# A change to a kernel

A Trainium2 kernel in raw Bass. Each change is traced through the code before it is run; then its result is given, and at the end why.

## The inputs

From the reference program:

~~~python
kernel_name = 'mk_flamingo_gated_d4_seqx_r8_8ba167'
~~~

The reference program's inputs, by name, type and shape:

~~~text
x: float32 [8, 100, 128]
ctx_1024: float32 [8, 1444, 128]
mask_1x1xSxS2_ik0: int32 [1, 1, 100, 1444]
mask_BxS2_bf1: bool [8, 1444]
g_xattn: float32 [4]
g_ffn: float32 [4]
L0_xattn_Wq: float32 [128, 128]
L0_xattn_bq: float32 [128]
L0_xattn_Wk: float32 [128, 128]
L0_xattn_bk: float32 [128]
L0_xattn_Wv: float32 [128, 128]
L0_xattn_bv: float32 [128]
L0_xattn_Wo: float32 [128, 128]
L0_xattn_bo: float32 [128]
L0_ffn_w_router: float32 [128]
L0_ffn_W1: float32 [128, 512]
L0_ffn_b1: float32 [512]
L0_ffn_W2: float32 [512, 128]
L0_ffn_b2: float32 [128]
L1_xattn_Wqkv: float32 [128, 384]
L1_xattn_bqkv: float32 [384]
L1_xattn_Wqkv_aux: float32 [128, 384]
L1_xattn_bqkv_aux: float32 [384]
L1_xattn_Wo: float32 [128, 128]
L1_xattn_bo: float32 [128]
L1_xattn_g: float32 [16]
L1_ffn_slot_init: float32 [64, 128]
L1_ffn_slot_scale: float32 [64, 1]
L1_ffn_w1: float32 [64, 256]
L1_ffn_b1: float32 [64]
L1_ffn_w2: float32 [64, 64]
L1_ffn_b2: float32 [64]
L1_ffn_gru_wih: float32 [384, 128]
L1_ffn_gru_whh: float32 [384, 128]
L1_ffn_gru_bih: float32 [384]
L1_ffn_gru_bhh: float32 [384]
L1_ffn_wv: float32 [128, 128]
L1_ffn_bv: float32 [128]
L1_ffn_wo: float32 [128, 128]
L1_ffn_bo: float32 [128]
L1_ffn_tau: float32 [1]
L2_xattn_ln_x_g: float32 [128]
L2_xattn_ln_x_b: float32 [128]
L2_xattn_ln_l_g: float32 [128]
L2_xattn_ln_l_b: float32 [128]
L2_xattn_qn_g: float32 [64]
L2_xattn_kn_g: float32 [64]
L2_xattn_Wq: float32 [128, 1024]
L2_xattn_Wkv: float32 [128, 2048]
L2_xattn_Wout: float32 [1024, 128]
L2_xattn_bout: float32 [128]
L2_ffn_W_fc: float32 [512, 128]
L2_ffn_ln_w: float32 [512]
L2_ffn_ln_b: float32 [512]
L2_ffn_W_proj: float32 [128, 512]
L3_xattn_Wq: float32 [128, 128]
L3_xattn_bq: float32 [128]
L3_xattn_Wk: float32 [128, 128]
L3_xattn_bk: float32 [128]
L3_xattn_Wv: float32 [128, 128]
L3_xattn_bv: float32 [128]
L3_ffn_uzman_embeddings: float32 [8, 128]
L3_ffn_W1: float32 [8, 128, 512]
L3_ffn_b1: float32 [8, 512]
L3_ffn_W2: float32 [8, 512, 128]
L3_ffn_b2: float32 [8, 128]
L3_ffn_onbellek_durumu: float32 [8]
~~~

## The kernel

This version passes the check below. Parts that the changes do not touch are left out, as marked.

~~~python
from contextlib import ExitStack
import concourse.bass as bass
from concourse import mybir
F32 = mybir.dt.float32
BF16 = mybir.dt.bfloat16
I32 = mybir.dt.int32
U8 = mybir.dt.uint8
ALU = mybir.AluOpType
ACT = mybir.ActivationFunctionType
AX = mybir.AxisListType
B, T, D = 8, 100, 128
H = 16
S2 = 1444
NCH = 12
CK = 121
LAST = S2 - (NCH - 1) * CK
# ... lines 17 to 24 left out
BANK = 512
LN_EPS = 1e-5
OFF = -1e30
GROUP = 4 * T
ROWS = [CK] * (NCH - 1) + [LAST]
FIRST_WEIGHTS = ("q0", "k0", "v0", "o0", "bq0", "bk0", "bv0", "bo0")
PAIR_OF_ONES = 1.0 + 0x3F80 / 2 ** 23
def flamingo(nc, A, out):
    ctx = ExitStack()
    with ctx:
        def sb(name, shape, dt=F32):
            return ctx.enter_context(nc.sbuf_tensor(name, shape, dt))
        sems = {}
        def sem(name):
            if name not in sems:
                sems[name] = ctx.enter_context(nc.semaphore(name))
            return sems[name]
# ... lines 42 to 49 left out
        ident = sb("ident", [128, 128])
        identb = sb("identb", [128, 128], BF16)
        low_rows = sb("low_rows", [32, 1])
        before = sb("before", [T, T])
        ones = sb("ones", [128, 128])
# ... lines 55 to 60 left out
        head_gates = sb("head_gates", [128, 2, H])
        ctxT = sb("ctxT", [D, (NCH + 1) * D])
        ctxk = sb("ctxk", [128, NCH + 1, D])
        M = sb("M", [128, 4 * GROUP])
        arena = sb("arena", [128, 13 * 1600])
        psum = ctx.enter_context(nc.psum_tensor("psum", [128, 8, BANK], F32))
# ... lines 67 to 84 left out
        Vo_w, o = carve(o, [128, NCH * H * 9])
        own_Vo_w, o = carve(o, [128, H * 9])
        P3, o = carve(o, [128, 3, 2 * GROUP])
        summed, o = carve(o, [128, GROUP])
        own_summed, o = carve(o, [128, GROUP])
        shares, o = carve(o, [T, 2, H])
# ... lines 91 to 99 left out
        Vo = Vo_w.rearrange("p (c h d) -> p c h d", c=NCH, h=H)
        own_Vo = own_Vo_w.rearrange("p (h d) -> p h d", h=H)
# ... lines 102 to 114 left out
        mB = sb("mB", [128, 4 * GROUP])
        xkT = sb("xkT", [D, S2 + T])
        qeff = sb("qeff", [D, H, T])
        Psum = sb("Psum", [128, 4 * GROUP])
        own_M = mB[0:T, :]
        kf = Psum[:, 0:S2]
        kr = qeff[:, :, :].rearrange("p h q -> p (h q)")[:, 0:S2]
        qf = Psum[:, 0:BT]
# ... lines 123 to 125 left out
        maski = Psum[:, 0:NCH * T]
# ... lines 127 to 139 left out
        qe3, o = carve(o, [D, BT + T])
        qkv3, o = carve(o, [T, B, 3 * D])
        q3c, o = carve(o, [D, T])
        P1, o = carve(o, [T, S2])
        PT3, o = carve(o, [128, NCH, T])
        AT3, o = carve(o, [D, T])
        y3, o = carve(o, [T, D])
        st3, o = carve(o, [T, 64])
        assert o <= w3a_off(), o
        S_all, _ = carve(0, [128, 13, 4 * GROUP])
        sq = Psum[:, 0:1024]
        stage = ctxT[:, :].rearrange("p (c d) -> p c d", c=NCH + 1)
        scratch = qeff[:, :, :].rearrange("p h q -> p (h q)")[:, 0:NCH * D].rearrange("p (c d) -> p c d", c=NCH)
        qn = xn[:, :, :].rearrange("p b d -> p (b d)")
        qnt = xnT[:, :].rearrange("p (t q) -> p t q", t=8)
        values2 = wideA[:, :, :].rearrange("p b d -> p (b d)")
# ... lines 156 to 161 stand in the diff
        kbias = sb("kbias", [128, B, NCH])
        kbc = sb("kbc", [128, NCH + 1])
        kmask = sb("kmask", [128, B, NCH], U8)
        block = ctx.enter_context(nc.Block())
        def bank(i, parts, cols):
            return psum[0:parts, i, 0:cols]
        def slot(s, parts, cols):
            return psum[0:parts, 2 * s:2 * s + 2, 0:cols]
        def bc(v, shape, at):
            return v.unsqueeze(at).broadcast_to(shape)
        def ternary_hidden(bb):
            if bb < 4:
                return hid[0:T, :, :].rearrange("p a b -> p (a b)")[:, bb * 512:(bb + 1) * 512]
            return (g0, g1, g2, g3)[bb - 4][0:T, :]
        class Ring:
            def __init__(self, name, size, plan):
# ... lines 178 to 197 left out
        class Uses:
            def __init__(self, name, uses, tail):
                self.uses, self.at = uses, {u[0:2]: n for n, u in enumerate(uses)}
# ... lines 201 to 206 left out
            def slot_of(self, *use):
                return self.uses[self.at[use]][2]
            def before_fill(self, pe, b, *use):
                n = self.at[use]
                same = [m for m, u in enumerate(self.uses) if u[2] == self.uses[n][2]]
                earlier = [m for m in same if m < n]
                m, lap = (earlier[-1], b) if earlier else (same[-1], b - 1)
                pe.wait_ge(self.emptied[self.uses[m][3]], self.emptied_count(lap, *self.uses[m][0:2]))
            def full_count(self, b, *use):
                return (b + 1) * self.nfull + self.at[use] + 1
            def emptied_count(self, b, *use):
                n = self.at[use]
                e = self.uses[n][3]
                return (b + 1) * self.per[e] + sum(u[3] == e for u in self.uses[:n + 1])
        def layer2_uses():
            order = [("norm", 0, "act")]
            for c in range(NCH + 1):
                if c < NCH:
                    order.append(("norm", c + 1, "act"))
                order += [("score", 2 * c, "dve"), ("score", 2 * c + 1, "act")]
            order += [("turn", 0, "dve"), ("turn", 1, "dve"), ("row", 0, "dve"), ("shift", 0, "act"), ("shift", 1, "act")]
            tail = [("context", 0, "act"), ("context", 1, "act"), ("query", 0, "dve"), ("turned", 0, "act"),
# ... lines 229 to 236 stand in the diff
        TURN, QUERY = 8, 10
        def attention_order(layer):
            units = [("max", 0, u, "dve") for u in range(2 * NCH)]
            head = []
            if layer == 1:
                head = [("max", 1, 0, "dve"), ("max", 1, 1, "dve")]
                units[16:16] = [("exp", 1, 0, "act"), ("exp", 1, 1, "act")]
                units[8:8] = [("turn", 1, 0, "dve"), ("turn", 1, 1, "dve"), ("row", 1, 0, "dve")]
            return (head + units
                    + [("turn", 0, 0, "dve"), ("turn", 0, 1, "dve"), ("keys", 0, 0, "act"), ("keys", 0, 1, "act"),
                       ("row", 0, 0, "dve"), ("values", 0, 0, "dve"), ("values", 0, 1, "dve")]
                    + [("exp", 0, u, "act") for u in range(2 * NCH)])
        FINISH = [(1, 5, 9), (1, 4, 7, 10)]
        OWN_WEIGHED, OWN_TAKEN = 19, 22
        ORDER = [attention_order(0), attention_order(1)]
# ... lines 252 to 256 left out
        def _(sp):
            sp.dma_start(x[:, :, :], A["x"].rearrange("b t d -> t b d")).then_inc(sem("first_loaded"), 16)
            for tile, name in ((ident, "c_ident"), (identb, "c_identb"), (low_rows, "c_low_rows"),
# ... lines 260 to 267 left out
            sp.dma_start(maski.bitcast(I32).rearrange("p (c q) -> p c q", c=NCH)[0:CK, 0:NCH - 1, :],
                         A["mask0"][0:(NCH - 1) * CK, :].rearrange("(c p) q -> p c q", p=CK)
                         ).then_inc(sem("first_loaded"), 16)
            sp.dma_start(maski.bitcast(I32).rearrange("p (c q) -> p c q", c=NCH)[0:LAST, NCH - 1, :],
                         A["mask0"][(NCH - 1) * CK:S2, :]).then_inc(sem("first_loaded"), 16)
# ... lines 273 to 277 left out
            with nc.allow_non_contiguous_dma(reason="a small mask, keys onto partitions"):
                for bb in range(B):
                    sp.dma_start(kmask[0:CK, bb, 0:NCH - 1],
                                 A["mask2"][bb, 0:(NCH - 1) * CK].rearrange("(c p) -> p c", p=CK)
                                 ).then_inc(sem("later_loaded"), 16)
                    sp.dma_start(kmask[0:LAST, bb, NCH - 1:NCH],
                                 A["mask2"][bb, (NCH - 1) * CK:S2].rearrange("(c p) -> p c", c=1)
                                 ).then_inc(sem("later_loaded"), 16)
            def load_keys(b, ctxk=ctxk):
                sp.dma_start(ctxk[0:CK, 0:NCH - 1, :],
                             A["ctx"][b, 0:(NCH - 1) * CK, :].rearrange("(c p) d -> p c d", p=CK)
                             ).then_inc(sem("ctx_keys_loaded"), 16)
                sp.dma_start(ctxk[0:LAST, NCH - 1, :], A["ctx"][b, (NCH - 1) * CK:S2, :]
                             ).then_inc(sem("ctx_keys_loaded"), 16)
            def stack_keys(layer, b, half):
                k0, k1 = (0, 6 * CK) if half == 0 else (6 * CK, S2)
                for r, part in enumerate(KEY_PART):
                    sp.dma_start(keys_st[16 * r:16 * r + 16, :, k0:k1], kparts[:, part, k0:k1]
                                 ).then_inc(sem(f"a{layer}_keys_stacked_{half}"), 16)
            def stack_queries(first, signal):
                for par in range(2):
                    for r, part in enumerate(QUERY_PART):
                        sp.dma_start(q1[16 * r + 8 * par:16 * r + 8 * par + 8, :, par * T:(par + 1) * T],
                                     qparts[64 * par:64 * par + 64, part, :][:, bass.ds(first, T)]
                                     ).then_inc(sem(signal), 16)
            def stack_own_keys(first, signal):
                for r, part in enumerate(KEY_PART):
                    sp.dma_start(own_keys_st[16 * r:16 * r + 16, :, :], own_kparts[:, part, :][:, bass.ds(first, T)]
# ... lines 306 to 383 left out
        def _(pe):
            def mm(o, l, r, start=True, stop=True, **k):
                return pe.matmul(o, l, r, start=start, stop=stop, skip_group_check=True, **k)
            def turn_xn(n):
                pe.wait_ge(sem("xn_ready"), n + 1)
                n = n if n < 4 else n - 1
                for half in range(2):
                    for i in range(4):
                        m = pe.transpose(bank(half, D, BANK)[:, i * T:(i + 1) * T], xn[:, 4 * half + i, :],
                                         ident[0:T, 0:T])
# ... lines 394 to 399 left out
            def attention(layer):
# ... lines 401 to 409 left out
                for c in range(NCH):
# ... lines 411 to 413 left out
                    m = mm(bank(bk, ROWS[c], BANK)[:, (c % 4) * D:(c % 4 + 1) * D],
                           ctxT[:, c * CK:c * CK + ROWS[c]], wv[:, :])
# ... lines 416 to 418 left out
                def finish(b, k):
# ... lines 420 to 422 left out
                    if k < layer + 1:
                        for j in range(4):
                            m = pe.transpose(bank(7, T, BANK)[:, j * 128:(j + 1) * 128],
                                             (summed, own_summed)[k][:, j * T:(j + 1) * T], ident[:, :])
                    elif k == layer + 1:
                        m = pe.transpose(bank(7, D, T), heads[:, :], ident[0:T, 0:T])
                    else:
                        mm(bank(7, T, D), headsT[:, :], wo[:, :], stop=False)
                        m = mm(bank(7, T, D), ones[0:1, 0:T], bo[0:1, :], start=False)
                    m.then_inc(sem(p + "heads_by_pe"), 1)
                with pe.Fori(0, B) as b:
                    def scores(n, g, u, q):
                        s = n % 3
                        c, hh = u // 2, u % 2
                        r = ROWS[c] if g == 0 else T
                        kst = keys_st if g == 0 else own_keys_st
                        masked = layer == 0
                        if masked:
                            for i in range(2):
                                mm(bank(2 * s + i, r, GROUP), identb[0:r, 0:r],
                                   bc(maskb[0:r, c, :], [r, 4, T], 1), stop=False)
                        for t in range(4):
                            m = mm(bank(2 * s + t // 2, r, GROUP)[:, (t % 2) * 2 * T:(t % 2 + 1) * 2 * T],
                                   kst[0:STACK, 4 * hh + t, c * CK:c * CK + r], q[0:STACK, 4 * hh + t, :],
                                   start=not masked)
                        m.then_inc(ring.full, 1)
                    def weigh(g, w, done):
                        c, hh = w // 2, w % 2
                        r = ROWS[c] if g == 0 else T
# ... lines 452 to 459 left out
                        for par in range(2):
                            for t in range(4):
# ... lines 462 to 464 left out
                                m = mm(psum[32 * t:32 * t + 9, 6 + g, col:col + T],
# ... lines 466 to 470 left out
                    for n, (kind, g, u, _) in enumerate(ORDER[layer]):
# ... lines 472 to 487 left out
                        elif kind == "turn":
                            r = CK if g == 0 else T
                            src = M if g == 0 else own_M
# ... lines 491 to 493 left out
                            for k in range(8):
                                h = 8 * u + k
                                m = pe.transpose(bank(2 * s + k // 4, T, BANK)[:, (k % 4) * CK:(k % 4) * CK + r],
                                                 src[0:r, h * T:(h + 1) * T], ident[0:r, 0:r])
                            m.then_inc(ring.full, 1)
                        elif kind == "row":
                            pe.wait_ge(sem(p + f"max_ready_{g}"), b + 1)
                            pe.transpose(bank(2 * s, 32, T), mx[:, g, :], ident[0:T, 0:T]).then_inc(ring.full, 1)
# ... lines 502 to 508 left out
                        elif kind == "values":
                            for k, c in enumerate(range(8) if u == 0 else range(8, NCH)):
                                m = mm(bank(2 * s + k // 4, ROWS[c], BANK)[:, (k % 4) * D:(k % 4 + 1) * D],
                                       ctxT[:, c * CK:c * CK + ROWS[c]], wv[:, :])
# ... lines 513 to 542 left out
            for bb in range(B):
# ... lines 544 to 546 left out
                m = mm(o, ones[0:1, 0:T], W["f0b2"][0:1, :], start=False)
# ... lines 548 to 559 left out
            mm(bank(2, D, 1), g0[0:NSLOT, 0:D], ones[0:NSLOT, 0:1])
            pe.transpose(bank(3, D, NSLOT), g0[0:NSLOT, 0:D], ident[0:NSLOT, 0:NSLOT]).then_inc(sem("slots_by_pe"), 1)
# ... lines 562 to 580 left out
            mm(bank(1, D, BANK), ones[0:T, :], big1[0:T, 0:B * NSLOT]).then_inc(sem("slots_by_pe"), 1)
            for bb in range(B):
                m = pe.transpose(bank(4 + bb // 4, NSLOT, BANK)[:, (bb % 4) * T:(bb % 4 + 1) * T],
                                 big1[0:T, bb * NSLOT:(bb + 1) * NSLOT], ident[0:T, 0:T])
            m.then_inc(sem("slots_by_pe"), 1)
            pe.wait_ge(sem("slots_by_dve"), STEP["gi_ready"])
            for g, bk in enumerate((2, 3, 6)):
                m = mm(bank(bk, D, BANK), W["f1wih"][:, g * D:(g + 1) * D], g3[:, :])
            m.then_inc(sem("slots_by_pe"), 1)
            pe.wait_ge(sem("slots_by_dve"), STEP["slots_new"])
            mm(bank(0, D, BANK), W["f1wv"][:, :], g2[:, :]).then_inc(sem("slots_by_pe"), 1)
            pe.wait_ge(sem("slots_by_act"), STEP["slot_values"])
            for bb in range(B):
                m = mm(bank(2 + bb // 4, NSLOT, BANK)[:, (bb % 4) * D:(bb % 4 + 1) * D],
                       g3[:, bb * NSLOT:(bb + 1) * NSLOT], W["f1wo"][:, :])
            m.then_inc(sem("slots_by_pe"), 1)
            pe.wait_ge(sem("slots_by_act"), STEP["slot_outputs"])
            for bb in range(B):
                o = bank(6 + bb // 4, T, BANK)[:, (bb % 4) * D:(bb % 4 + 1) * D]
                mm(o, hid[0:NSLOT, 1, bb * T:(bb + 1) * T], big2[0:NSLOT, bb * D:(bb + 1) * D], stop=False)
                m = mm(o, ones[0:1, 0:T], W["f1bo"][0:1, :], start=False)
# ... lines 602 to 607 stand in the diff
                ring.before_fill(pe, b, *use)
                return ring.slot_of(*use)
            def filled(m):
                m.then_inc(ring.full, 1)
            def turn_context(b):
                pe.wait_ge(sem("a2_keys_normalised"), b + 2)
                for half, chunks in enumerate((range(0, 8), range(8, 13))):
                    s = fill(b, "context", half)
                    for k, c in enumerate(chunks):
                        m = pe.transpose(bank(2 * s + k // 4, D, BANK)[:, (k % 4) * CK:(k % 4) * CK + rows[c]],
                                         stage[0:rows[c], c, :], ident[0:rows[c], 0:rows[c]])
                    filled(m)
            def project_queries(b):
                pe.wait_ge(ring.emptied["act"], ring.emptied_count(b, "context", 1))
                s = fill(b, "query", 0)
                for i in range(2):
                    m = mm(bank(2 * s + i, T, BANK), xkT[:, S2:S2 + T], W["q2"][:, i * BANK:(i + 1) * BANK])
                filled(m)
            def carry_queries(b):
                pe.wait_ge(sem("a2_q_normalised"), b + 2)
                s = fill(b, "turned", 0)
                for t in range(8):
                    m = pe.transpose(bank(2 * s + t // 4, D, BANK)[:, (t % 4) * T:(t % 4 + 1) * T],
                                     qn[:, t * D:(t + 1) * D], ident[0:T, 0:T])
# ... lines 632 to 641 left out
            def finish2(b, k):
                if k == 0:
                    pe.wait_ge(sem("a2_contexts_copied_by_dve"), b + 1)
                    pe.wait_ge(sem("a2_contexts_copied_by_act"), b + 1)
                    for h in range(H):
                        m = mm(bank(6 + h // 8, T, BANK)[:, (h % 8) * DH:(h % 8 + 1) * DH],
                               mB[:, h * T:(h + 1) * T], W["kv2"][:, H * DH + h * DH:H * DH + (h + 1) * DH])
                elif k == 1:
                    pe.wait_ge(sem("a2_heads_by_dve"), 2 * b + 1)
                    for t in range(8):
                        m = pe.transpose(bank(6 + t // 4, D, BANK)[:, (t % 4) * T:(t % 4 + 1) * T],
                                         values2[:, t * D:(t + 1) * D], ident[0:T, 0:T])
                else:
# ... lines 655 to 657 left out
                    m = mm(bank(6, T, D), ones[0:1, 0:T], W["bo2"][0:1, :], start=False)
# ... lines 659 to 666 left out
            with pe.Fori(0, B) as b:
                def norms(c):
# ... lines 669 to 671 left out
                    for i in range(2):
                        m = mm(bank(2 * s + i, rows[c], BANK), columns2(c), W["kv2"][:, i * BANK:(i + 1) * BANK])
# ... lines 674 to 676 left out
                for c in range(13):
                    if c < NCH:
                        norms(c + 1)
                    for half in range(2):
# ... lines 681 to 683 left out
                        for i in range(2):
                            j = 2 * half + i
                            m = mm(bank(2 * s + i, rows[c], GROUP), columns2(c), qeff[:, 4 * j:4 * j + 4, :])
# ... lines 687 to 689 left out
                for half in range(2):
                    pe.wait_ge(sem("a2_column_max"), 2 * b + half + 1)
                    s = fill(b, "turn", half)
                    for k in range(8):
                        h = 8 * half + k
                        m = pe.transpose(bank(2 * s + k // 4, T, BANK)[:, (k % 4) * CK:(k % 4 + 1) * CK],
                                         M[0:CK, h * T:(h + 1) * T], ident[0:CK, 0:CK])
# ... lines 697 to 699 left out
                filled(pe.transpose(bank(2 * s, 16, T), stat[0:T, 0, 0:16], ident[0:T, 0:T]))
                for half in range(2):
                    pe.wait_ge(sem("a2_shift_ready"), 2 * b + half + 1)
                    s = fill(b, "shift", half)
                    for i in range(2):
                        j = 2 * half + i
                        m = mm(bank(2 * s + i, 128, GROUP), ones[0:16, :], M[0:16, j * GROUP:(j + 1) * GROUP])
                    filled(m)
                last = [u for u in ring.uses[0:ring.nhead] if u[2] == 2][-1]
                for c in range(13):
                    r = rows[c]
                    pe.wait_ge(sem("a2_probs_ready"), b * 13 + c + 1)
                    if c == 0:
                        pe.wait_ge(ring.emptied[last[3]], ring.emptied_count(b, *last[0:2]))
                        pe.wait_ge(sem("a2_heads_by_dve"), 2 * b + 2)
                        pe.wait_ge(sem("a2_stage_copied"), b + 1)
# ... lines 716 to 721 stand in the diff
                        turn_context(b)
# ... lines 723 to 735 stand in the diff
            pe.wait_ge(sem("stages_by_dve"), STEP["ternary_sums"])
            mm(bank(2, 128, 2), ones[:, :], small[:, 16:18]).then_inc(sem("ternary_scale"), 1)
            turn_xn(5)
            pe.wait_ge(sem("stages_by_dve"), STEP["ternary_ready"])
            for bb in range(B):
                if bb >= 2:
                    pe.wait_ge(sem("f2_gelu"), bb - 1)
                mm(bank(2 + bb % 2, T, BANK), xnT[:, bb * T:(bb + 1) * T], W["f2fc"][:, :]
                   ).then_inc(sem("f2_hidden_psum"), 1)
            for bb in range(B):
                pe.wait_ge(sem("f2_normalised"), bb + 1)
                if bb >= 2:
                    pe.wait_ge(sem("f2_turned"), bb - 1)
                for f in range(4):
                    m = pe.transpose(bank(4 + bb % 2, 128, BANK)[:, f * T:(f + 1) * T],
                                     big1[0:T, (bb % 2) * 512 + f * 128:(bb % 2) * 512 + (f + 1) * 128],
                                     ident[0:T, 0:T])
# ... lines 753 to 778 left out
            with pe.Fori(0, B) as b:
                pe.wait_ge(sem("a3_exp"), b + 1)
                pe.wait_ge(sem("a3_turned_copied"), b + 1)
                for c in range(NCH):
                    m = pe.transpose(bank(4 + c // 4, ROWS[c], BANK)[:, (c % 4) * T:(c % 4 + 1) * T],
                                     P1[:, c * CK:c * CK + ROWS[c]], ident[0:T, 0:T])
# ... lines 785 to 789 left out
                for c in range(NCH):
                    m = mm(bank(7, D, T), ctxk[0:ROWS[c], c, :], PT3[0:ROWS[c], c, :], start=c == 0, stop=c == NCH - 1)
# ... lines 792 to 796 left out
            pe.transpose(bank(2, D, E3), g0[0:E3, 0:D], ident[0:E3, 0:E3]).then_inc(sem("experts_by_pe"), 1)
# ... lines 798 to 812 left out
            for bb in range(B):
                m = pe.transpose(bank(bb // 4, E3, BANK)[:, (bb % 4) * T:(bb % 4 + 1) * T],
                                 g2[0:T, bb * E3:(bb + 1) * E3], ident[0:T, 0:T])
# ... lines 816 to 835 left out
        def _(act):
# ... lines 837 to 848 left out
            def turned(n):
                root_of_rows()
                n = n if n < 4 else n - 1
                for half in range(2):
                    act.wait_ge(sem("xnT_in_psum"), 2 * n + half + 1)
                    act.copy(xnT[:, half * HALF:(half + 1) * HALF], bank(half, D, HALF)
# ... lines 855 to 857 left out
            def attention(layer):
# ... lines 859 to 867 left out
                def second_part(count):
                    act.wait_ge(sem(p + "keys_rest"), count)
                    act.copy(kparts[:, 1, :], kr).then_inc(sem(p + "key_parts_2"), 1)
# ... lines 871 to 883 left out
                with act.Fori(0, B) as b:
                    act.wait_ge(sem(p + "queries_stacked"), 16 * 12 * (b + 1))
                    for dst in (q2, own_q2)[0:layer + 1]:
                        i = act.copy(dst[0:SHIFT, :, :], q1[0:SHIFT, :, :])
# ... lines 888 to 890 left out
                    act.copy(Vo[:, :, :, 0:8], Vn.rearrange("p c (h d) -> p c h d", h=H)
                             ).then_inc(sem(p + "values_placed"), 1)
                    done = 0
                    for n, (kind, g, u, _) in enumerate(ORDER[layer]):
# ... lines 895 to 897 left out
                        if kind == "exp":
                            r = ROWS[u // 2] if g == 0 else T
# ... lines 900 to 902 left out
                            act.activation(P3[0:r, done % 3, :].rearrange("p (a k) -> p a k", a=2),
                                           slot(n % 3, r, GROUP), ACT.Exp).then_inc(ring.emptied["act"], 1)
# ... lines 905 to 939 left out
            act.copy(hid[0:NSLOT, 1, :].rearrange("p (a k) -> p a k", a=2), slot(2, NSLOT, HALF)
# ... lines 941 to 952 left out
            act.copy(big2[0:NSLOT, :].rearrange("p (a k) -> p a k", a=2), slot(1, NSLOT, BANK)
# ... lines 954 to 959 left out
            act.sem_inc(sem("a2_contexts_copied_by_act"), 1)
# ... lines 961 to 963 left out
            def take_norms(b, r, c, at):
                act.wait_ge(sem("a2_squares_summed"), event(b, c))
                act.activation(n2[0:r, at, :], n2[0:r, at, :], ACT.Sqrt).then_inc(sem("a2_norms"), 1)
            def copy_context(b):
                act.wait_ge(ring.full, ring.full_count(b, "context", 0))
                act.copy(xkT[:, 0:8 * CK].rearrange(pair, a=2), slot(ring.slot_of("context", 0), D, 4 * CK)
# ... lines 970 to 972 left out
                act.copy(xkT[:, S2:S2 + T], bank(2 * s + 1, D, T))
                act.copy(xkT[:, 8 * CK:S2], bank(2 * s, D, S2 - 8 * CK)).then_inc(ring.emptied["act"], 1)
# ... lines 975 to 978 left out
            def carry(b):
# ... lines 980 to 983 left out
                for half in range(2):
                    act.wait_ge(ring.full, ring.full_count(b, "carried", half))
                    act.copy(qeff[:, 8 * half:8 * half + 8, :].rearrange("p (t a) q -> p a t q", a=2),
                             slot(ring.slot_of("carried", half), D, GROUP).rearrange("p a (t q) -> p a t q", t=4)
                             ).then_inc(ring.emptied["act"], 1)
            def place_context():
                act.copy(ctxk[:, :, :], stage).then_inc(sem("a2_stage_copied"), 1)
            def copy_values(b):
                act.wait_ge(sem("a2_heads_by_pe"), 3 * b + 2)
                act.copy(xnT[:, :].rearrange(pair, a=2), slot(3, D, HALF)).then_inc(sem("a2_heads_by_act"), 1)
# ... lines 994 to 997 left out
            with act.Fori(0, B) as b:
                rows = ROWS + [T]
                def square_keys(c):
                    act.wait_ge(ring.full, ring.full_count(b, "norm", c))
                    act.activation(sq[0:rows[c], :].rearrange(pair, a=2), slot(ring.slot_of("norm", c), rows[c], BANK),
                                   ACT.Square).then_inc(ring.emptied["act"], 1)
                square_keys(0)
                take_norms(b, rows[0], 0, 0)
                for c in range(13):
                    r = rows[c]
# ... lines 1008 to 1010 left out
                    for half, heads_of in ((0, range(ACT_HEADS)), (1, range(8))):
                        act.wait_ge(ring.full, ring.full_count(b, "score", 2 * c + half))
                        s = ring.slot_of("score", 2 * c + half)
                        for k in heads_of:
                            h = 8 * half + k
                            i = act.activation(S_all[0:r, c, h * T:(h + 1) * T],
                                               bank(2 * s + k // 4, r, GROUP)[:, (k % 4) * T:(k % 4 + 1) * T],
                                               ACT.Copy, scale=rk[0:r, c % 2, h:h + 1])
                        i.then_inc(sem("a2_scaled_by_act") if half == 0 else ring.emptied["act"], 1)
                    if c < NCH:
                        take_norms(b, rows[c + 1], c + 1, (c + 1) % 2)
                    if c == VALUES_TURNED + 1:
                        copy_values(b)
                act.activation(warm[:, :], ones[0:1, 0:1], ACT.Exp)
                for half in range(2):
                    act.wait_ge(ring.full, ring.full_count(b, "shift", half))
                    act.copy(mB[:, 2 * half * GROUP:(2 * half + 2) * GROUP].rearrange(pair, a=2),
                             slot(ring.slot_of("shift", half), 128, GROUP)).then_inc(ring.emptied["act"], 1)
                for half in range(2):
                    act.wait_ge(sem("a2_scores_shifted"), b * 14 + half + 1)
                    cols = slice(2 * half * GROUP, 2 * (half + 1) * GROUP)
                    i = act.activation(S_all[0:rows[0], 0, cols], S_all[0:rows[0], 0, cols], ACT.Exp,
                                       bias=kbc[0:rows[0], 0:1])
                i.then_inc(sem("a2_probs_ready"), 1)
                for c in range(13):
                    if c > 0:
                        act.wait_ge(sem("a2_scores_shifted"), b * 14 + c + 2)
                        act.activation(S_all[0:rows[c], c, :], S_all[0:rows[c], c, :], ACT.Exp,
                                       bias=kbc[0:rows[c], c:c + 1]).then_inc(sem("a2_probs_ready"), 1)
                    if c == CENTRE + 1:
                        square_context(b)
                    if c == VARIANCE + 1:
                        root_variances(b)
                    if c == TURN + 1:
                        copy_context(b)
                    if c == QUERY + 1:
                        square_queries(b)
                carry(b)
                act.wait_ge(sem("a2_keys_used"), b + 1)
                act.copy(mB[:, 2 * GROUP:4 * GROUP].rearrange(pair, a=2), slot(3, D, GROUP)
                         ).then_inc(sem("a2_contexts_copied_by_act"), 1)
                place_context()
            copy_values(B)
            turned(5)
            for bb in range(B):
                act.wait_ge(sem("f2_hidden_psum"), bb + 1)
                act.activation(ternary_hidden(bb), bank(2 + bb % 2, T, BANK), ACT.Gelu).then_inc(sem("f2_gelu"), 1)
            root_of_rows()
            for bb in range(B):
                act.wait_ge(sem("f2_turned_psum"), bb + 1)
                act.copy(big2[:, (bb % 2) * 400:(bb % 2) * 400 + 400], bank(4 + bb % 2, 128, 4 * T)
                         ).then_inc(sem("f2_turned"), 1)
            turned(6)
            act.wait_ge(sem("q3T_psum"), 1)
            act.activation(q3T[:, :].rearrange("p (a k) -> p a k", a=2), slot(1, D, HALF), ACT.Identity,
                           bias=W["bq3"][:, 0:1]).then_inc(sem("stages_by_act"), 1)
            act.wait_ge(sem("qe3_psum"), 1)
            act.copy(qe3[:, 0:BT].rearrange("p (a k) -> p a k", a=2), slot(0, D, HALF)).then_inc(sem("stages_by_act"), 1)
            with act.Fori(0, B) as b:
# ... lines 1070 to 1077 left out
                act.copy(AT3[:, :], bank(7, D, T)).then_inc(sem("a3_context_copied"), 1)
# ... lines 1079 to 1095 left out
            act.copy(big2[0:E3, 0:BT].rearrange("p (a k) -> p a k", a=2), slot(0, E3, HALF)
# ... lines 1097 to 1100 left out
        def _(pool):
            def split_keys(layer, copied, count):
                p = f"a{layer}_"
                pool.wait_ge(*copied)
                pool.tensor_tensor(kr, kf, kparts[:, 0, :], ALU.subtract).then_inc(sem(p + "keys_rest"), 1)
                pool.wait_ge(sem(p + "key_parts_2"), count)
                pool.tensor_tensor(kparts[:, 2, :], kr, kparts[:, 1, :], ALU.subtract
                                   ).then_inc(sem(p + "keys_split"), 1)
            for layer in (0, 1):
                ring = rings[layer]
                split_keys(layer, (sem(f"a{layer}_key_parts_1"), 1), 1)
                with pool.Fori(0, B) as b:
                    split_keys(layer, (ring.emptied["act"], ring.emptied_count(b, position(layer, "keys", 0, 1))),
                               b + 2)
            def gain_and_bias(b):
                pool.wait_ge(sem("a2_stage_scaled"), b + 2)
                kk, ks = stage[:, 0:NCH, :], [128, NCH, D]
                pool.tensor_tensor(kk, kk, bc(W["lnxg"][:, :], ks, 1), ALU.mult).then_inc(sem("a2_gained"), 1)
                pool.wait_ge(sem("a2_gained"), b + 2)
# ... lines 1120 to 1135 stand in the diff
            def link(i):
                own[0] += 1
                i.then_inc(sem("dve_step"), 1)
                dve.wait_ge(sem("dve_step"), own[0])
            roots = [0]
            def invert_roots(at):
                dve.sem_inc(sem("variances_ready"), 1)
                roots[0] += 1
                dve.wait_ge(sem("deviations_ready"), roots[0])
                link(dve.reciprocal(at, at))
            def norm_rows(dst, src, parts, n, width, scratch, st):
                shape = [parts, n, width]
                link(dve.tensor_reduce(st[:, 0, 0:n], src, AX.X, ALU.add))
                link(dve.tensor_scalar(st[:, 1, 0:n], st[:, 0, 0:n], 1.0 / width, None, ALU.mult))
                link(dve.tensor_tensor(dst, src, bc(st[:, 1, 0:n], shape, 2), ALU.subtract))
                link(dve.tensor_tensor(scratch, dst, dst, ALU.mult))
# ... lines 1152 to 1165 left out
            link(dve.memset(ones[:, :], 1.0))
# ... lines 1167 to 1180 left out
            link(dve.tensor_scalar(maskb[0:CK, 0:NCH - 1, :], mi[0:CK, 0:NCH - 1, :], 0, OFF, ALU.is_equal, ALU.mult))
# ... lines 1182 to 1201 left out
            def attention(layer):
# ... lines 1203 to 1207 left out
                per = STEPS[layer]
                bv = W["bv0"] if layer == 0 else bv1
                nf = 3 + layer
                link(dve.memset(psum[:, 6:8, :], 1.0))
# ... lines 1212 to 1214 left out
                link(dve.tensor_copy(Vn[0:CK, 0:8, :].rearrange("p (a c) d -> p a (c d)", a=2), psum[0:CK, 4:6, :]))
                link(dve.tensor_copy(Vn[0:CK, 8:11, :].rearrange("p c d -> p (c d)"), bank(0, CK, 3 * D)))
# ... lines 1217 to 1223 left out
                def finish(b, k, step):
                    dve.wait_ge(sem(p + "heads_by_pe"), b * nf + k + 1)
                    if k < G:
                        turned = bank(7, T, BANK).rearrange("p (h d) -> p h d", h=H)
# ... lines 1228 to 1231 left out
                        i = dve.tensor_tensor(dst.rearrange("p (h d) -> p h d", h=H), turned[:, :, 0:8],
                                              bc(shares[:, k, :], [T, H, HD], 2), ALU.mult)
# ... lines 1234 to 1241 left out
                with dve.Fori(0, B) as b:
                    k = [0]
                    def step(i):
                        k[0] += 1
                        i.then_inc(own_sem, 1)
                        dve.wait_ge(own_sem, b * per + k[0])
                    if layer == 1:
                        step(dve.tensor_copy(own_Vo[0:T, :, 0:8],
                                             vs.rearrange("p b (h d) -> p (b h) d", h=H)[:, bass.ds(b * H, H), :]))
                    for n, (kind, g, u, _) in enumerate(ORDER[layer]):
# ... lines 1252 to 1255 left out
                        if kind == "max":
                            r = ROWS[u // 2] if g == 0 else T
                            dst = (M if g == 0 else own_M)[0:r, 800 * (u % 2):800 * (u % 2) + 800].rearrange(
                                "p (a k) -> p a k", a=2)
                            if u < 2:
                                i = dve.tensor_copy(dst, slot(s, r, GROUP))
                            else:
                                dve.wait_ge(ring.emptied["dve"], ring.emptied_count(b, position(layer, "max", g, u - 2)))
                                i = dve.tensor_tensor(dst, slot(s, r, GROUP), dst, ALU.max)
# ... lines 1265 to 1267 left out
                            if layer == 1 and g == 0 and u == OWN_TAKEN:
                                dve.wait_ge(sem(p + "probs_used"), b * used + 2 + 3)
                                dve.tensor_copy(own_summed[:, :], bank(7, 128, GROUP)).then_inc(sem(p + "sums_copied"), 1)
                        elif kind == "turn":
                            r = CK if g == 0 else T
                            places = mx[:, g, :].rearrange("p (a r h) -> p r h a", a=2, r=2)
                            for a in range(2):
                                src = bank(2 * s + a, T, 4 * CK).rearrange("p (h a k) -> p h a k", h=2, a=2)[:, :, :, 0:r]
# ... lines 1276 to 1292 left out
                        elif kind == "values":
                            if u == 0:
                                dve.wait_ge(sem(p + "values_placed"), b + 1)
                                dve.tensor_copy(Vn[0:CK, 0:8, :].rearrange("p (a c) d -> p a (c d)", a=2),
                                                slot(s, CK, BANK)).then_inc(ring.emptied["dve"], 1)
                            else:
                                step(dve.tensor_copy(Vn[0:CK, 8:11, :].rearrange("p c d -> p (c d)"),
                                                     bank(2 * s, CK, 3 * D)))
# ... lines 1301 to 1304 left out
                    dve.tensor_copy(summed[:, :], bank(6, 128, GROUP)).then_inc(sem(p + "sums_copied"), 1)
# ... lines 1306 to 1329 left out
            link(dve.tensor_tensor(tmp, sr, bc(ident[0:T, 0:T], sh, 1), ALU.mult))
# ... lines 1331 to 1487 left out
            per = STEPS[2]
# ... lines 1489 to 1491 left out
            def sum_squares(b, r, c, at, squares, step):
                step(dve.tensor_reduce(n2[0:r, at, :], squares[0:r, :].rearrange("p (h d) -> p h d", h=H), AX.X, ALU.add))
                step(dve.tensor_scalar(n2[0:r, at, :], n2[0:r, at, :], 1.0 / DH, 1e-16, ALU.mult, ALU.max))
                dve.sem_inc(sem("a2_squares_summed"), 1)
            def invert_norms(b, r, c, at, step):
                dve.wait_ge(sem("a2_norms"), event(b, c))
                step(dve.reciprocal(rk[0:r, at, :], n2[0:r, at, :]))
# ... lines 1499 to 1520 left out
            with dve.Fori(0, B) as b:
                k = [0]
                def step(i):
                    k[0] += 1
                    i.then_inc(sem("a2_dve_step"), 1)
                    dve.wait_ge(sem("a2_dve_step"), b * per + k[0])
                def square_sums(c):
                    dve.wait_ge(ring.emptied["act"], ring.emptied_count(b, "norm", c))
                    sum_squares(b, rows[c], c, c % 2, sq, step)
                rows = ROWS + [T]
                step(dve.tensor_copy(kbc[:, 0:NCH], kbias[:, :, :].rearrange("p b c -> p (b c)")[:, bass.ds(b * NCH, NCH)]))
                square_sums(0)
                invert_norms(b, rows[0], 0, 0, step)
                for c in range(13):
                    r = rows[c]
# ... lines 1536 to 1538 left out
                    mine = S_all[0:r, c, ACT_HEADS * T:8 * T]
                    step(dve.tensor_tensor(mine.rearrange("p (h q) -> p h q", q=T),
                                           bank(2 * ring.slot_of("score", 2 * c) + 1, r, GROUP)
# ... lines 1542 to 1545 left out
                    halves = [(M[0:r, j * 2 * GROUP:(j + 1) * 2 * GROUP], S_all[0:r, c, j * 2 * GROUP:(j + 1) * 2 * GROUP])
                              for j in range(2)]
                    for j, (m, new) in enumerate(halves):
# ... lines 1549 to 1558 left out
                    if c < NCH:
                        invert_norms(b, rows[c + 1], c + 1, (c + 1) % 2, step)
# ... lines 1561 to 1565 left out
                for half in range(2):
                    dve.wait_ge(ring.full, ring.full_count(b, "turn", half))
                    step(dve.tensor_reduce(stat[0:T, 0, 8 * half:8 * half + 8].rearrange("p (a h) -> p a h", a=2),
                                           slot(ring.slot_of("turn", half), T, 4 * CK)
# ... lines 1570 to 1573 left out
                for half in range(2):
                    step(dve.tensor_tensor(M[0:16, 8 * half * T:8 * (half + 1) * T].rearrange("p (h q) -> p h q", h=8),
                                           bc(bank(2 * ring.slot_of("row", 0), 16, T), [16, 8, T], 1),
                                           bc(ident[0:16, 8 * half:8 * (half + 1)], [16, 8, T], 2), ALU.mult))
                    dve.sem_inc(sem("a2_shift_ready"), 1)
                dve.sem_inc(ring.emptied["dve"], 1)
                for half in range(2):
                    dve.wait_ge(ring.emptied["act"], ring.emptied_count(b, "shift", half))
                    cols = slice(2 * half * GROUP, 2 * (half + 1) * GROUP)
                    dve.tensor_tensor(S_all[0:rows[0], 0, cols], S_all[0:rows[0], 0, cols], mB[0:rows[0], cols],
                                      ALU.subtract).then_inc(sem("a2_scores_shifted"), 1)
                for c in range(13):
                    r = rows[c]
                    if c > 0:
                        dve.tensor_tensor(S_all[0:r, c, :], S_all[0:r, c, :], mB[0:r, :], ALU.subtract
                                          ).then_inc(sem("a2_scores_shifted"), 1)
                    if c == CENTRE:
                        centre(b, step)
                        place_latents(b)
                    if c == VARIANCE:
# ... lines 1594 to 1609 stand in the diff
                dve.reciprocal(shares2[:, :], bank(2 * ring.slot_of("sum", 0), T, H)).then_inc(ring.emptied["dve"], 1)
                dve.wait_ge(ring.emptied["dve"], ring.emptied_count(b, "sum", 0))
                assert k[0] == per, k[0]
            divide_values(B)
            take_output(B)
            dve.wait_ge(sem("a2_heads_by_dve"), 2 * (B + 1))
            link(dve.scalar_tensor_tensor(out=x[:, :, :], in0=wideB[:, 1:, :], scalar=gates[0:T, 2:3], in1=x[:, :, :],
                                          op0=ALU.mult, op1=ALU.add))
            link(dve.tensor_reduce(small[:, 16:17], W["f2fc"][:, :], AX.X, ALU.add, apply_absolute_value=True))
            link(dve.tensor_reduce(small[:, 17:18], W["f2proj"][:, :, :], AX.XY, ALU.add, apply_absolute_value=True))
            dve.sem_inc(sem("stages_by_dve"), 1)
            dve.wait_ge(sem("ternary_scale"), 1)
            link(dve.tensor_scalar(small[:, 18:20], bank(2, 128, 2), 1.0 / (4 * D * D), 1e-6, ALU.mult, ALU.add))
            link(dve.tensor_scalar(small[:, 20:22], small[:, 18:20], 0.5, None, ALU.mult))
            link(dve.tensor_scalar(small[:, 22:24], small[:, 18:20], -0.5, None, ALU.mult))
            for w, i in ((W["f2fc"][:, :], 0), (W["f2proj"][:, :, :].rearrange("p a b -> p (a b)"), 1)):
# ... lines 1626 to 1664 left out
            def shift3(b, step):
# ... lines 1666 to 1668 left out
                step(dve.tensor_reduce(st3[:, 40:44], psum[0:T, 0:4, 0:KQ], AX.X, ALU.max))
# ... lines 1670 to 1675 left out
            per = STEPS[3]
# ... lines 1677 to 1683 left out
            with dve.Fori(0, B) as b:
                k = [0]
                def step(i):
                    k[0] += 1
                    i.then_inc(sem("a3_dve_step"), 1)
                    dve.wait_ge(sem("a3_dve_step"), b * per + k[0])
# ... lines 1690 to 1696 left out
                dve.tensor_copy(PT3[0:CK, 0:8, :].rearrange("p (a c) q -> p a (c q)", a=2), slot(2, CK, GROUP))
                dve.tensor_copy(PT3[0:CK, 8:11, :].rearrange("p c q -> p (c q)"), bank(6, CK, 3 * T))
# ... lines 1699 to 1787 left out
def milestones(*names):
    return {name: i + 1 for i, name in enumerate(names)}
STEP = {}
STEP.update(milestones("key_mask_cleared", "layer0_setup", "q1_split", "layer1_setup", "stage_cleared", "latents_ready",
                       "ternary_sums", "ternary_ready", "arena_free_for_experts", "layer3_setup",
                       "y_ready"))
STEP.update(milestones("gates_ready", "head_gate_exp", "router_exp", "k1_ready", "q3T_ready", "qe3_ready"))
STEP.update(milestones("slots_turned", "slot_bias_psum", "f1_hidden_psum", "route_logits", "gh_psum", "slot_inputs",
                       "alpha_turned", "gx_psum", "slot_values_psum", "slot_outputs_psum"))
STEP.update(milestones("slots_scaled", "slot_mean", "slotsT_ready", "slot_bias", "logits_shifted", "alpha_ready",
                       "gi_ready", "gate_r_sum", "gate_z_sum", "gate_n_sum", "slots_new"))
STEP.update(milestones("logits_exp", "alphaT_ready", "gate_r_exp", "gate_z_exp", "gate_n_tanh", "slot_values",
                       "slot_outputs"))
STEP.update(milestones("experts_turned", "expert_scores", "expert_weights_psum", "expert_biases"))
STEP.update(milestones("squares_ready", "experts_normalised", "expert_columns", "expert_shifted", "expert_weights",
                       "expert_biases_taken"))
STEP.update(milestones("expert_exp", "expert_weights_turned"))
# ... lines 1805 to 1811 stand in the diff
    import numpy as np
    import ml_dtypes
    import concourse.bacc as bacc
    from concourse.bass_utils import run_bass_kernel_spmd
    v = {k: np.asarray(a) for k, a in inputs.items()}
    def col(a, k=1):
        return a.reshape(k, -1).T
    def rep(a, n):
        return np.broadcast_to(a.reshape(1, -1), (n, a.size))
    p = {}
    p["x"] = v["x"]
    p["ctx"] = v["ctx_1024"]
    p["ctxT"] = v["ctx_1024"].transpose(0, 2, 1)
    p["mask0"] = v["mask_1x1xSxS2_ik0"][0, 0].T
    p["mask2"] = v["mask_BxS2_bf1"].view(np.uint8)
    p["gates"] = rep(np.concatenate([v["g_xattn"], v["g_ffn"]]), 128)
# ... lines 1828 to 1834 left out
    def places(a):
        n = a.shape[0] // H
# ... lines 1837 to 1890 left out
    p["w_k2T"] = v["L2_xattn_Wkv"][:, 0:H * DH].reshape(D, 8, 128).transpose(2, 1, 0)
# ... lines 1892 to 1920 left out
~~~

## The check

Each version is built for the chip and then run in the instruction-level simulator with its race detector on. The run must end, and the outputs must be finite and agree with the reference within bounds. A version can fail by a data race, a semaphore race, a deadlock, NaN or inf, wrong values, a read of memory that it has not written, or a refusal by the build. The simulator fills memory that was never written with NaN and refuses most reads of bytes that still belong to an earlier tile.

## Change 1, to the kernel above

~~~diff
--- before.py
+++ after.py
@@ -156,6 +156,7 @@
         values2T = xnT[:, :].rearrange("p (t q) -> p t q", t=8)
         attended2 = wideB[:, :, :].rearrange("p b d -> p (b d)")
         shares2 = sb("shares2", [T, 16])
+        totals = M[:, 0:4 * T].rearrange("p (j q) -> p j q", j=4)
         warm = sb("warm", [1, 1])
         n2 = sb("n2", [128, 2, 16])
         rk = sb("rk", [128, 2, 16])
@@ -229,8 +230,6 @@
                     ("carried", 0, "act"), ("carried", 1, "act"), ("sum", 0, "dve")]
             return ([(k, i, n % 3, e) for n, (k, i, e) in enumerate(order)]
                     + [(k, i, n % 2, e) for n, (k, i, e) in enumerate(tail)], len(order))
-        DVE_SUMS = (6, 9, 12)
-        POOL_SUMS = [c for c in range(NCH + 1) if c not in DVE_SUMS]
         VALUES, VALUES_TURNED, PROJECTED = 1, 4, 7
         CENTRE, VARIANCE, SCALE = 0, 3, 5
         ACT_HEADS = 4
@@ -602,6 +601,7 @@
             m.then_inc(sem("ffn1_out"), 1)
             ring = rings[2]
             rows = ROWS + [T]
+            one_of_32 = ident[:, :].rearrange("p (j k) -> p j k", j=4)[:, :, 0]
             def columns2(c):
                 return xkT[:, min(c * CK, S2):min(c * CK, S2) + rows[c]]
             def fill(b, *use):
@@ -716,6 +716,10 @@
                     for j in range(4):
                         m = mm(bank(4 + j, D, GROUP), ctxk[0:r, c, :], S_all[0:r, c, j * GROUP:(j + 1) * GROUP],
                                start=c == 0, stop=c == 12)
+                    for h in range(H):
+                        at = 32 * (h % 4)
+                        m = mm(psum[at:at + 32, 4 + h // 4, GROUP:GROUP + T], ones[0:r, 0:32],
+                               S_all[0:r, c, h * T:(h + 1) * T], start=False, stop=c == 12)
                     if c == 12:
                         m.then_inc(sem("a2_keys_used"), 1)
                     if c == TURN:
@@ -723,13 +727,10 @@
                     if c == QUERY:
                         project_queries(b)
                 carry_queries(b)
-                pe.wait_ge(sem("a2_pool_summed"), (len(POOL_SUMS) - 1) * (b + 1))
-                pe.wait_ge(sem("a2_dve_summed"), b + 1)
+                pe.wait_ge(sem("a2_totals_copied"), b + 1)
                 s = fill(b, "sum", 0)
-                for h in range(H):
-                    for part, tile in enumerate((Psum, M)):
-                        m = mm(bank(2 * s, T, H)[:, h:h + 1], tile[0:CK, h * T:(h + 1) * T], ones[0:CK, 0:1],
-                               start=h + part == 0, stop=part == 1)
+                for j in range(4):
+                    m = mm(bank(2 * s, T, H)[:, 4 * j:4 * j + 4], totals[:, j, :], one_of_32, start=j == 0)
                 filled(m)
             for k in range(3):
                 finish2(B, k)
@@ -1120,16 +1121,7 @@
                 pool.tensor_tensor(kk, kk, bc(W["lnxb"][:, :], ks, 1), ALU.add).then_inc(sem("a2_keys_normalised"), 1)
             gain_and_bias(-1)
             with pool.Fori(0, B) as b:
-                for k, c in enumerate(POOL_SUMS[1:]):
-                    r = (ROWS + [T])[c]
-                    pool.wait_ge(sem("a2_probs_ready"), b * 13 + c + 1)
-                    if k > 0:
-                        pool.wait_ge(sem("a2_pool_summed"), b * (len(POOL_SUMS) - 1) + k)
-                    before_c = S_all[0:r, 0, :] if k == 0 else Psum[0:r, :]
-                    pool.tensor_tensor(Psum[0:r, :], before_c, S_all[0:r, c, :], ALU.add
-                                       ).then_inc(sem("a2_pool_summed"), 1)
-                    if c == SCALE - 1:
-                        gain_and_bias(b)
+                gain_and_bias(b)
         @block.vector
         def _(dve):
             own = [0]
@@ -1594,16 +1586,9 @@
                         variance(b, step)
                     if c == SCALE:
                         scale(b, step)
-                    if c == DVE_SUMS[1] + 2:
-                        r = rows[DVE_SUMS[0]]
-                        dve.wait_ge(sem("a2_probs_ready"), b * 13 + DVE_SUMS[1] + 1)
-                        step(dve.tensor_tensor(M[0:r, :], S_all[0:r, DVE_SUMS[0], :], S_all[0:r, DVE_SUMS[1], :], ALU.add))
                 normalise_queries(b, step)
-                r = rows[DVE_SUMS[2]]
-                dve.wait_ge(sem("a2_probs_ready"), b * 13 + DVE_SUMS[2] + 1)
-                dve.tensor_tensor(M[0:r, :], M[0:r, :], S_all[0:r, DVE_SUMS[2], :], ALU.add
-                                  ).then_inc(sem("a2_dve_summed"), 1)
                 dve.wait_ge(sem("a2_keys_used"), b + 1)
+                dve.tensor_copy(totals, psum[:, 4:8, GROUP:GROUP + T]).then_inc(sem("a2_totals_copied"), 1)
                 dve.tensor_copy(mB[:, 0:2 * GROUP].rearrange(pair, a=2), slot(2, D, GROUP)
                                 ).then_inc(sem("a2_contexts_copied_by_dve"), 1)
                 dve.wait_ge(ring.full, ring.full_count(b, "sum", 0))
@@ -1805,7 +1790,7 @@
 SHIFT, STACK = 16 * 6, 16 * 6 + 4
 KEY_PART = (0, 0, 0, 1, 1, 2)
 QUERY_PART = (0, 1, 2, 0, 1, 0)
-STEPS = [9, 16, 82, 12]
+STEPS = [9, 16, 81, 12]
 def w3a_off():
     return 128 * 0 + 4 * BT + 3 * 1024 + 4 * 512
 def kernel(**inputs):
~~~

### Trace

1. Hunks in order.
- `totals` is a view of `M[:, 0:400]`, shaped [128, 4, 100].
- `DVE_SUMS` and `POOL_SUMS` go.
- `one_of_32` is ident columns 0, 32, 64, 96, shaped [128, 4].
- PE gets 16 matmuls per chunk into banks 4 to 7, columns 400 to 499, and `a2_keys_used` moves to the last of them.
- The `sum` fill waits on `a2_totals_copied` and uses four matmuls.
- Pool loses its adds and keeps `gain_and_bias(b)`.
- DVE loses two adds and gains a copy of banks 4 to 7 into `totals`.
- `STEPS[2]` goes from 82 to 81.

2. Do the new sums accumulate correctly with `start=False`? At c=0 the four context matmuls run first with `start=c == 0`. Each writes 128 partitions of bank 4+j. The Trainium skill's PSUM page says such a matmul clears the bits of the whole 2 KiB bank on every quadrant it writes. Columns 400 to 499 are then clear, so head 0's sum (partitions 0..31, bank 4) overwrites and sets the bits. At c=6 both kinds add. At c=12 both add and stop. No start falls between c=0 and c=12 in these banks, because the tail ring uses `n % 2`, which is slots 0 and 1, banks 0 to 3. The accumulation holds.

3. Are the operands legal? The stationary operand is `ones[0:r, 0:32]`, the moving one is `S_all[0:r, c, h*T:(h+1)*T]` with N=100, and the output is 32 partitions starting at 0, 32, 64 or 96. Columns end at 500 of 512. Rows r are 121, 113 (1444 - 1331) or 100, all starting at partition 0, so there is one row position. The four column positions are separate quadrants. `ones` is filled by `link(dve.memset(ones[:, :], 1.0))`. All legal.

4. Is the final arithmetic right? For j=1 the product gives out[q, 4+i] = totals[32i, 1, q]. Bank 5 holds heads 4 to 7, with head 4+i at partition 32i, so column 4+i gets head 4+i. j=0 starts the group, and j=1..3 write columns whose bits are clear. The 16 columns are filled and match the reader's `bank(..., T, H)`. All 128 partitions of `totals` are written by the copy, since four strips of 32 cover them, so the K=128 contraction reads no unwritten bytes.

5. Is `M` free when `totals` is written? Its last PE readers are the `shift` matmuls on `M[0:16, ...]`, issued before the chunk loop. DVE writes `totals` after `dve.wait_ge(sem("a2_keys_used"), b + 1)`, and PE matmuls complete in order, so those reads are over. The next lap's writes to `M` come after DVE's `ring.full` wait for `("sum", 0)`, so the PE read of `totals` precedes them. Closed in both directions.

6. Do the counts agree? The only removed `step(...)` is the add at `DVE_SUMS[1] + 2`. The other removed add used `a2_dve_summed`, and the new copy uses `a2_totals_copied`. Thus 82 - 1 = 81, satisfying `assert k[0] == per`. The copied count is b+1 on lap b: 1, 4 at b=3, 8 at b=7. PE waits for the same numbers.

7. Can PE, DVE and ACT block each other? PE finishes c=12, runs `carry_queries(b)` and then waits for the copy. Behind query normalisation DVE needs only `a2_keys_used`, raised earlier on PE. DVE then waits for `sum`, which PE fills after the copy. No cycle.

8. Do the removed waits leave a hole? `a2_pool_summed` guarded Psum and S_all against reuse. Nothing printed now reads Psum as sums, so ACT's `sq` has only its own readers. S_all is now read by PE up to `a2_keys_used`, which both DVE and ACT wait for before the next lap. Pool's `gain_and_bias(b)` still waits for `a2_stage_scaled` at b+2. That call merely starts earlier, and its data wait is its own. Uses of the removed names in left-out lines cannot be checked.

9. Who touches banks 4 to 7 after `a2_keys_used`? DVE's new line is `dve.tensor_copy(totals, psum[:, 4:8, GROUP:GROUP + T])`, which reads banks 4, 5, 6 and 7. ACT has `act.wait_ge(sem("a2_keys_used"), b + 1)`, then `act.copy(mB[:, 2 * GROUP:4 * GROUP]..., slot(3, D, GROUP))`, which reads banks 6 and 7 on all 128 partitions. Before the change DVE read slot 2 (banks 4, 5) and ACT slot 3 (banks 6, 7), so they were disjoint.

10. Does anything order the two reads? ACT passes `carry(b)` first, which waits for `carried`, filled by PE in `carry_queries(b)`. PE's wait there is `a2_q_normalised` at b+2, part of query normalisation and upstream of the totals copy. The signal `a2_totals_copied` is waited for only by PE, after `carry_queries`. So ACT's path to slot 3 never includes completion of the DVE copy. On lap 0 both need only `a2_keys_used` = 1 plus the query chain. The same holds on lap 3 and lap 7.

11. Does a read against a read matter? The PSUM page says VectorE and ScalarE reads of one bank and quadrant collide even at disjoint columns. Columns 400..499 against 0..399 of bank 6 are such a pair. In likely timing, DVE's 400-element copy starts near the moment PE begins `carry_queries`, while ACT still has the turned and carried copies ahead of it, so actual overlap is improbable. What remains is an unordered pair, harmful only if the checker judges by order and counts reads.

12. Are next-lap PE writes to banks 6 and 7 safe? `finish2(b, 0)` waits for both contexts-copied signals, and PE has already waited for `a2_totals_copied`. Closed.

13. Weighing. Arithmetic, bits, counts and reuse of `M` all close. The one open place is DVE's copy of banks 6 and 7 beside ACT's copy of slot 3, with no semaphore between them. It is a bank conflict by order, though probably not by simulated time. The forecast is a reported race on that pair, with considerable doubt because both accesses are reads.

Verdict before the run: it fails with a data race (chance of passing: 46 in 100).

### Result

The version failed with a data race.

~~~text
PsumBankConflict: PSUM bank conflict (core 0): Activation READ(psum) and the earlier DVE READ(psum) both use PSUM bank 6, partitions 0-31, and nothing orders them: the earlier instruction is DVE instruction #1104 and engine Activation is only synchronized with DVE instructions through #1103.
Prior Instruction I-6764 : DVE TensorCopy wait:S[a2_keys_used]>=R[DVE_tmp_6107] out=[dt.float32@M_set:[[1600, 128], [1, 400]]] in=[dt.float32@psum_set+2448:[[4096, 128], [512, 4], [1, 100]]]  update:S[a2_totals_copied]++1
Current Instruction I-4722 : ACT TensorCopy wait:S[a2_keys_used]>=R[Activation_tmp_4284] out=[dt.float32@mB_set+800:[[1600, 128], [1, 800]]] in=[dt.float32@psum_set+3072:[[4096, 128], [512, 2], [1, 400]]]  update:S[a2_contexts_copied_by_act]++1
~~~

## Trying a fix

Steps 9 to 11 found this pair: DVE #1104, psum+2448, is the `totals` read of banks 4 to 7; Activation at psum+3072 is the slot 3 copy. A repair must put that ACT copy after `a2_totals_copied` reaches b + 1.

~~~diff
--- before.py
+++ after.py
@@ -1049,4 +1049,5 @@
                 carry(b)
                 act.wait_ge(sem("a2_keys_used"), b + 1)
+                act.wait_ge(sem("a2_totals_copied"), b + 1)
                 act.copy(mB[:, 2 * GROUP:4 * GROUP].rearrange(pair, a=2), slot(3, D, GROUP)
                          ).then_inc(sem("a2_contexts_copied_by_act"), 1)
~~~

The added wait orders ACT's read of banks 6 and 7 after DVE's totals read, whose increment brings the count to b + 1. DVE reaches that copy after query normalisation, which needs only ACT work before the added wait, so no cycle appears. Next lap, `finish2` on PE waits for ACT's copy before the banks are reused. No step count changes. The remaining risk is a second fault, hidden so far, in the new matmuls or in left-out lines. Chance of passing: 85 in 100.

The patched version passed the check.

The run confirms that the added wait removes the reported pair and that no deadlock or second fault shows; the patched version was not run on a chip. It cures the fault and keeps every part of change 1. It gives up any overlap of ACT's slot 3 copy with DVE's `totals` copy; the wait is not the only repair, although the try says "must": ACT could itself copy the `totals` columns of banks 6 and 7, with a count that PE waits for, and DVE only those of banks 4 and 5. Splitting the copy while DVE still reads banks 6 and 7 would leave the pair unordered. That `normalise_queries` needs only earlier ACT work rests on left-out lines.

## Why change 1 failed

The deciding rule is the Trainium skill's, on its PSUM page: VectorE and ScalarE on one bank and quadrant at once collide, reads against reads and disjoint columns included. The check asks for an order between such a pair.

Before the change DVE's copy after `a2_keys_used` took only `slot(2, D, GROUP)`, so disjoint banks protected ACT's line without a wait. On a chip an overlap raises `PSUM_COLLISION`, and colliding reads mostly return wrong data.

The trace in hindsight. The forecast was right. Steps 9 and 10 decided it: the shared banks, then no wait between the two copies.

Step 11 is false in "harmful only if the checker judges by order and counts reads": the PSUM page, which the step cites, has ScalarE and VectorE reads raise the error and return mostly wrong data when they overlap, so a chip can be harmed. Its "actual overlap is improbable" is a guess about timing, not run.

Step 10's path through `carry(b)` rested partly on left-out lines; the message settles it. Step 13's doubt over two reads is settled too: the checker counts them. The patched version keeps the `start=False` sums, the `M` reuse and the count of 81, and it passed, which supports steps 2, 5 and 6.

To carry over. When a copy out of PSUM is widened to more banks, list which other engine reads or writes each bank it now spans, in the same 32-partition quadrants and at any column, and find the wait or chain of waits that orders the pair, even if both only read.
